# A change to a kernel

A Trainium2 kernel in raw Bass. Each change is traced through the code before it is run; then its result is given, and at the end why.

## The inputs

From the reference program:

~~~python
kernel_name = 'mk_macaron_d1_jaxref_r8_06abbe'
_drawn_inputs = setup_inputs
def setup_inputs(seed: int=0):
    np.random.seed(seed)
    _w = jnp.asarray
    def _L0_attn_setup():
        import jax, jax.numpy as jnp
        import numpy as np
        EMBED = 128
        HEADS = 16
        key = jax.random.key(seed)
        ks = jax.random.split(key, 6)
        N, S = (1, 512)
        half = EMBED // 2
        x = jax.random.normal(ks[0], (N, S, EMBED), dtype=jnp.float32)
        Wq = jax.random.normal(ks[1], (half, half), dtype=jnp.float32) * 0.02
        Wk = jax.random.normal(ks[2], (half, half), dtype=jnp.float32) * 0.02
        Wv = jax.random.normal(ks[3], (half, half), dtype=jnp.float32) * 0.02
        Wo = jax.random.normal(ks[4], (EMBED, half), dtype=jnp.float32) * 0.02
        bo = jnp.zeros((EMBED,), dtype=jnp.float32)
        return {'x': x, 'Wq': Wq, 'Wk': Wk, 'Wv': Wv, 'Wo': Wo, 'bo': bo}
    _L0_attn_in = _L0_attn_setup()
    def _L0_ffn_setup():
        import jax, jax.numpy as jnp
        import numpy as np
        E, TOP_K, D, H = (8, 2, 128, 256)
        B, S = (2, 256)
        key = jax.random.key(seed)
        ks = jax.random.split(key, 10)
        s = 0.02
        return {'x': jax.random.normal(ks[0], (B, S, D), dtype=jnp.float32), 'gate_w': jax.random.normal(ks[1], (E, D), dtype=jnp.float32) * s, 'gate_b': jnp.zeros((E,), dtype=jnp.float32), 'w0': jax.random.normal(ks[2], (E, H, D), dtype=jnp.float32) * s, 'b0': jnp.zeros((E, H), dtype=jnp.float32), 'w1': jax.random.normal(ks[3], (E, H, D), dtype=jnp.float32) * s, 'b1': jnp.zeros((E, H), dtype=jnp.float32), 'w2': jax.random.normal(ks[4], (E, D, H), dtype=jnp.float32) * s, 'b2': jnp.zeros((E, D), dtype=jnp.float32)}
    _L0_ffn_in = _L0_ffn_setup()
    _d = {'L0_attn_x': _L0_attn_in['x'], 'L0_attn_Wq': _L0_attn_in['Wq'], 'L0_attn_Wk': _L0_attn_in['Wk'], 'L0_attn_Wv': _L0_attn_in['Wv'], 'L0_attn_Wo': _L0_attn_in['Wo'], 'L0_attn_bo': _L0_attn_in['bo'], 'L0_ffn_gate_w': _L0_ffn_in['gate_w'], 'L0_ffn_gate_b': _L0_ffn_in['gate_b'], 'L0_ffn_w0': _L0_ffn_in['w0'], 'L0_ffn_b0': _L0_ffn_in['b0'], 'L0_ffn_w1': _L0_ffn_in['w1'], 'L0_ffn_b1': _L0_ffn_in['b1'], 'L0_ffn_w2': _L0_ffn_in['w2'], 'L0_ffn_b2': _L0_ffn_in['b2']}
    _x0 = _d['L0_attn_x']
    _d['L0_attn_x'] = jax.random.normal(jax.random.fold_in(jax.random.key(seed), 1), (16, 256, 128), dtype=_x0.dtype)
    del _x0
    return _d
def setup_inputs(seed=0):
    import zlib
    import numpy as np
    out = dict(_drawn_inputs(seed))
    spreads = {'L0_attn_bo': (0.0, 0.1),
     'L0_ffn_gate_b': (0.0, 0.1),
     'L0_ffn_b0': (0.0, 0.8),
     'L0_ffn_b1': (0.0, 0.8),
     'L0_ffn_b2': (0.0, 0.1)}
    factors = {'L0_attn_Wq': 8.0,
     'L0_attn_Wk': 8.0,
     'L0_attn_Wv': 8.0,
     'L0_attn_Wo': 8.0,
     'L0_ffn_w0': 8.0,
     'L0_ffn_w1': 8.0,
     'L0_ffn_w2': 7.903}
    for name, (base, spread) in spreads.items():
        noise = np.random.default_rng([zlib.crc32(name.encode()), seed]).standard_normal(out[name].shape)
        drawn = base * np.exp(spread * noise) if base else spread * noise
        out[name] = jnp.asarray(drawn.astype(out[name].dtype))
    for name, factor in factors.items():
        out[name] = (out[name] * factor).astype(out[name].dtype)
    return out
~~~

## The kernel

This version passes the check below. Parts that the changes do not touch are left out, as marked.

~~~python
import itertools
from contextlib import ExitStack
import concourse.bass as bass
from concourse import mybir
ALU = mybir.AluOpType
ACT = mybir.ActivationFunctionType
AX = mybir.AxisListType
F32 = mybir.dt.float32
F32R = mybir.dt.float32r
BF16 = mybir.dt.bfloat16
U32 = mybir.dt.uint32
I32 = mybir.dt.int32
P = 128
NB, S = 16, 256
TOKENS = NB * S
TILES = TOKENS // P
E, HID = 8, 256
CH = HID // P
UNITS = E * CH
T = 512
TG = T // P
# ... lines 22 to 29 stand in the diff
LIMITS = TOKENS // SLOTS
def closed(part):
    return part == PARTS - 1 or REGION_OF[part + 1] > REGION_OF[part]
def carried(part):
    return part > 0 and REGION_OF[part - 1] == REGION_OF[part]
def part_blocks(part):
    whole = [i for i in range(part + 1) if REGION_OF[i] == REGION_OF[part]]
    rows, ragged = 2 * T * sum(PART_GROUPS[i] for i in whole), E * (SLOTS - 1)
    earlier = sum(part_blocks(i) for i in whole[:-1])
    return ((rows + ragged) // SLOTS if closed(part) else -(-(rows - ragged) // SLOTS)) - earlier
BLOCKS = tuple(part_blocks(i) for i in range(PARTS))
LISTED = max(BLOCKS)
SPARE = max(sum(n for n, i in zip(BLOCKS, REGION_OF) if i == r) - sum(g for g, i in zip(PART_GROUPS, REGION_OF) if i == r)
            * 2 * T // SLOTS for r in REGION_OF)
ROWS = E * REGION + SPARE * SLOTS
def first_group(part):
# ... lines 46 to 51 stand in the diff
    return g - first_group(REGION_OF.index(REGION_OF[group_part(g)]))
def ends_part(g):
    return g + 1 == first_group(group_part(g) + 1)
def block_part(q):
    part = max(i for i in range(PARTS) if first_block(i) <= q)
    return part, q - first_block(part)
SECOND = PARTS - 2
EARLY = PART_GROUPS[0] + 2
FFN_BLOCKS = (first_block(SECOND), first_block(PARTS) - first_block(SECOND))
# ... lines 61 to 68 left out
for kind, n in dict(iota=E, limit=LIMITS, base=E, upto=E * E, block=LISTED, block_row=LISTED, twice=TILES, dumped=2,
                    piece=E * PIECES).items():
# ... lines 71 to 73 left out
    if value > 0:
        eng.wait_ge(sem, value)
def macaron(nc, x, gate_wT, gate_b, w0T, b0T, w1T, b1T, w2T, b2, wqT, wkT, wvT, woT, bo, out):
    x_dram = x.rearrange("b (p j) d -> p b j d", j=2)
# ... lines 78 to 84 stand in the diff
            return ctx.enter_context(nc.sbuf_tensor(name, shape, dt))
        xs = sb("x_tokens", [P, TILES, P])
        ident = sb("ident", [P, P])
        identb = sb("identb", [P, P], BF16)
        before = sb("before", [P, P], BF16)
# ... lines 90 to 100 left out
        ps = ctx.enter_context(nc.psum_tensor("ps", [P, 8, T], F32))
        const = dict(ident=ident, before=before, ones=ones, gw=gw, gb=gb, neg_half=neg_half, no_rows=no_rows, expert=of_row,
                     **{name: numbers[:, at:at + n] for name, (at, n) in NUMBER_AT.items()})
        route = router(nc, ctx, xs, const, b_table, ps, x_rows)
        blocks = experts(nc, ctx, route, const, (w_table, w2_table, b_table, chosen), ps, x_rows, y_rows, y_tokens)
# ... lines 106 to 118 left out
        def _(pe):
# ... lines 120 to 123 left out
        def _(act):
# ... lines 125 to 128 left out
        def _(pool):
# ... lines 130 to 133 left out
        def _(dve):
# ... lines 135 to 138 left out
        def _(sp):
            first["sp"](sp)
            attn["sp"](sp)
            second["sp"](sp)
def router(nc, c, xs, const, b_table, ps, x_rows):
# ... lines 144 to 149 stand in the diff
        return c.enter_context(nc.sbuf_tensor(f"route_{n}", shape, dt))
    def sem(n):
        return c.enter_context(nc.semaphore(f"route_{n}"))
    stats, mv = sb("stats", [P, TG, 6]), sb("mv", [P, 2, TG, 2])
# ... lines 154 to 157 left out
    top_i, top_f = sb("top_i", [P, TG, E], U32), sb("top_f", [P, TG, 2])
    diff, th = sb("diff", [P, TG]), sb("th", [P, TG])
    pick, prod = sb("pick", [P, GROUPS, 2, TG, E]), sb("prod", [P, 2, TG, E])
# ... lines 161 to 163 left out
    w12, rows = sb("w12", [P, 2, TILES]), sb("rows", [P, 2, 2 * TILES], U32)
    spare = sb("spare", [P, 2])
    over, blocks = sb("over", [P, E, LIMITS]), sb("blocks", [P, E])
    taken, first, ahead = sb("taken", [P, E + 1]), sb("first", [P, 1]), sb("ahead", [P, E])
    within = sb("within", [P, E + 1])
# ... lines 169 to 178 stand in the diff
    xT_ready, xT_done, logits_ready = sem("xT_ready"), sem("xT_done"), sem("logits_ready")
    top_done, diff_ready, index_done, topf_done = sem("top_done"), sem("diff_ready"), sem("index_done"), sem("topf_done")
    tanh_ready, w12_done = sem("tanh_ready"), sem("w12_done")
    match_done, hot_ready, gained_done, run_ready = sem("match_done"), sem("hot_ready"), sem("gained_done"), sem("run_ready")
    pos_ready, prod_done, place_done, rows_ready = sem("pos_ready"), sem("prod_done"), sem("place_done"), sem("rows_ready")
    sent = [sem(f"sent{i}") for i in range(RX)]
    list_step, list_ready, tails_ready = sem("list_step"), sem("list_ready"), sem("tails_ready")
    find_step, found = sem("find_step"), sem("found")
    own_ready, cols_ready, cols_done = sem("own_ready"), sem("cols_ready"), sem("cols_done")
    marked, marks_blank = sem("marked"), sem("marks_blank")
    def bank(g):
        return BANK[g]
    def through(name, g):
        part = group_part(g)
        if name == "positions" and ends_part(g):
# ... lines 194 to 196 left out
    def closed_parts(part):
        return len([i for i in range(part) if closed(i)])
# ... lines 199 to 202 left out
    def blank(eng):
        eng.memset(xn[:, :, :, WEIGHTS:XCOLS], 0.0).then_inc(marks_blank, 1)
        eng.memset(taken[:, E:E + 1], 0.0).then_inc(marks_blank, 1)
        eng.memset(within[:, 0:1], 0.0).then_inc(marks_blank, 1)
    def dve_stats(dve, g):
# ... lines 208 to 217 left out
        nc.vector.tensor_scalar(vare[:, g % 2], mv[:, g % 2, :, 1], EPS, None, ALU.add).then_inc(vare_ready, 1)
    def pool_rstd(pool, g):
        pool.wait_ge(vare_ready, g + 1)
        wait(pool, xn_ready, g - 1)
        nc.gpsimd.tensor_tensor(rstd[:, g % 2], vare[:, g % 2], const["neg_half"][:], ALU.pow).then_inc(rstd_done, 1)
        if by_act(g):
            pool.wait_ge(rstd_done, powers(g) - 2)
            nc.gpsimd.tensor_tensor(lean[:, g % 2], mv[:, g % 2, :, 0], rstd[:, g % 2], ALU.mult).then_inc(rstd_done, 1)
            pool.wait_ge(rstd_done, powers(g) - 1)
            nc.gpsimd.tensor_scalar(lean[:, g % 2], lean[:, g % 2], -1.0, None, ALU.mult).then_inc(rstd_done, 1)
# ... lines 228 to 230 left out
        return sum(3 if by_act(i) else 1 for i in range(g + 1))
# ... lines 232 to 239 left out
    def dve_norm(dve, g):
# ... lines 241 to 243 left out
        for t in range(TG):
            i = nc.vector.tensor_scalar(xn[:, g % RX, t, 0:P], xs[:, tile(g, t), :], mv[:, g % 2, t, 0:1],
                                        rstd[:, g % 2, t:t + 1], ALU.subtract, ALU.mult)
        i.then_inc(xn_ready, 1)
    def pe_transpose(pe, g):
        pe.wait_ge(xn_ready, g + 1)
        for before in [i for i in range(g) if bank(i) == bank(g)][-1:]:
            pe.wait_ge(prod_done, before + 1)
            if ends_part(before):
                part = group_part(before)
# ... lines 254 to 260 stand in the diff
        mm.then_inc(xT_ready, 1)
    def act_xT(act, g):
        act.wait_ge(xT_ready, g + 1)
        wait(act, logits_ready, g)
        nc.scalar.activation(xT[:], ps[:, bank(g), :], ACT.Copy).then_inc(xT_done, 1)
    def pe_logits(pe, g):
        pe.wait_ge(xT_done, g + 1)
        pe.matmul(ps[:, LOGITS[g], 0:TG * E], const["ident"][:], const["gb"][:].unsqueeze(1).broadcast_to([P, TG, E]),
# ... lines 269 to 272 left out
    def dve_top(dve, g):
# ... lines 274 to 282 left out
        nc.vector.tensor_tensor(diff[:], top[:, :, 0], top[:, :, 1], ALU.subtract).then_inc(diff_ready, 1)
# ... lines 284 to 292 left out
    def dve_weights(dve, g):
        dve.wait_ge(tanh_ready, g + 1)
        if g < GROUPS:
            cols = slice(g * TG, (g + 1) * TG)
            nc.vector.tensor_scalar(w12[:, 0, cols], th[:], 0.25, 0.25, ALU.mult, ALU.add)
            nc.vector.tensor_scalar(w12[:, 1, cols], th[:], -0.25, 0.25, ALU.mult, ALU.add).then_inc(w12_done, 1)
        else:
            weights = xn[:, g % RX, :, WEIGHTS:FIRST]
            nc.vector.tensor_scalar(weights[:, :, 0], th[:], 0.25, 0.25, ALU.mult, ALU.add)
            nc.vector.tensor_scalar(weights[:, :, 1], th[:], -0.5, None, ALU.mult).then_inc(w12_done, 1)
    def dve_pick(dve, g):
        dve.wait_ge(topf_done, g + 1)
        at, region = group_at(g), REGION_OF[group_part(g)]
# ... lines 306 to 308 left out
        if g >= GROUPS:
# ... lines 310 to 312 left out
            nc.vector.tensor_copy(marks[:, :, 1:2], const["twice"][:, first:first + TG].unsqueeze(2)).then_inc(marked, 1)
# ... lines 314 to 318 left out
        nc.vector.tensor_tensor(hot[:], pick[:, g % GROUPS, 0], pick[:, g % GROUPS, 1], ALU.add).then_inc(hot_ready, 1)
        dve.wait_ge(hot_ready, g + 1)
        nc.vector.tensor_reduce(gained[:], hot[:].rearrange("p t e -> p e t"), AX.X, ALU.add).then_inc(gained_done, 1)
        dve.wait_ge(gained_done, g + 1)
        nc.vector.tensor_tensor(run[:, (at + 1) % 2], run[:, at % 2], gained[:], ALU.add).then_inc(run_ready, 1)
    def pe_positions(pe, g):
        pe.wait_ge(hot_ready, g + 1)
        at, region = group_at(g), REGION_OF[group_part(g)]
# ... lines 327 to 346 left out
    def positions_read(eng, g):
        eng.wait_ge(prod_done, g + 1)
    def pool_send(pool, g, ts=range(TG)):
# ... lines 350 to 363 left out
    def dve_list(dve, part):
        last, done = first_group(part + 1) - 1, listing(part)
        dve.wait_ge(pos_ready, last + 1)
        total = ps[:, bank(last), 96:96 + E]
        if closed(part):
            nc.vector.tensor_tensor(tail_row[:, part], total, const["base"], ALU.add).then_inc(tails_ready, 1)
        nc.vector.scalar_tensor_tensor(out=over[:], in0=total.unsqueeze(2).broadcast_to([P, E, LIMITS]),
                                       scalar=-0.5 if closed(part) else -float(SLOTS),
                                       in1=const["limit"].unsqueeze(1).broadcast_to([P, E, LIMITS]),
                                       op0=ALU.add, op1=ALU.is_ge).then_inc(list_step, 1)
        dve.wait_ge(list_step, done + 1)
        nc.vector.tensor_reduce(blocks[:], over[:], AX.X, ALU.add).then_inc(list_step, 1)
        done += 2
        if carried(part):
            dve.wait_ge(marks_blank, 3)
            dve.wait_ge(list_step, done)
            nc.vector.tensor_tensor(blocks[:], blocks[:], taken[:, 0:E], ALU.subtract).then_inc(list_step, 1)
            nc.vector.tensor_tensor(ahead[:], taken[:, 1:E + 1], taken[:, 0:E], ALU.subtract).then_inc(list_step, 1)
            done += 2
        dve.wait_ge(list_step, done)
        nc.vector.tensor_tensor(summed[:], blocks[:].unsqueeze(1).broadcast_to([P, E, E]),
                                const["upto"].rearrange("p (a b) -> p a b", b=E), ALU.mult).then_inc(list_step, 1)
        over_before = blocks
        if carried(part):
            nc.vector.tensor_tensor(ahead[:], blocks[:], ahead[:], ALU.subtract).then_inc(list_step, 1)
            over_before, done = ahead, done + 1
            dve.wait_ge(list_step, done + 1)
        nc.vector.tensor_scalar(skip[:], over_before[:], -float(SLOTS), float(REGION), ALU.mult, ALU.add).then_inc(list_step, 1)
        dve.wait_ge(list_step, done + 2)
        nc.vector.tensor_reduce(ends[:], summed[:], AX.X, ALU.add).then_inc(list_step, 1)
    def dve_listed(dve, part):
        n, done = BLOCKS[part], listing(part) + 5 + 3 * carried(part)
        dve.wait_ge(list_step, done)
        nc.vector.tensor_tensor(ended[:, 0:n], ends[:].unsqueeze(1).broadcast_to([P, n, E]),
                                const["block"][:, 0:n].unsqueeze(2).broadcast_to([P, n, E]), ALU.is_le).then_inc(list_step, 1)
        dve.wait_ge(list_step, done + 1)
        nc.vector.tensor_tensor(skips[:, 0:n], ended[:, 0:n], skip[:].unsqueeze(1).broadcast_to([P, n, E]),
                                ALU.mult).then_inc(list_step, 1)
        nc.vector.tensor_reduce(who[:, part, 0:n], ended[:, 0:n], AX.X, ALU.add).then_inc(list_step, 1)
        dve.wait_ge(list_step, done + 3)
        nc.vector.tensor_reduce(start[:, 0:n], skips[:, 0:n], AX.X, ALU.add).then_inc(list_ready, 1)
        nc.vector.tensor_scalar(listed[:, part, 1, 0:n], who[:, part, 0:n], float(E - 1), None, ALU.min).then_inc(list_ready, 1)
        wait(dve, cols_ready, part)
        nc.vector.tensor_scalar(own[:, 0:n], who[:, part, 0:n], const["expert"][:, 0:1], None, ALU.is_equal).then_inc(own_ready, 1)
        dve.wait_ge(list_ready, 3 * part + 2)
        if carried(part):
            nc.vector.scalar_tensor_tensor(out=listed[:, part, 0, 0:n], in0=start[:, 0:n], scalar=first[:, 0:1],
                                           in1=const["block_row"][:, 0:n], op0=ALU.add, op1=ALU.add).then_inc(list_ready, 1)
        else:
            nc.vector.tensor_tensor(listed[:, part, 0, 0:n], start[:, 0:n], const["block_row"][:, 0:n], ALU.add).then_inc(list_ready, 1)
        if not closed(part):
            nc.vector.tensor_scalar(within[:, 1:E + 1], ends[:], float(n), None, ALU.min).then_inc(list_step, 1)
            dve.wait_ge(list_step, done + 4)
            nc.vector.tensor_tensor(taken[:, 0:E], within[:, 1:E + 1], within[:, 0:E], ALU.subtract).then_inc(list_step, 1)
            dve.wait_ge(list_step, done + 5)
            nc.vector.tensor_scalar(first[:], taken[:, 0:1], float(SLOTS), None, ALU.mult).then_inc(list_step, 1)
    def pe_cols(pe, part):
        n = BLOCKS[part]
        pe.wait_ge(own_ready, part + 1)
        for k in range(2 * CH):
            mm = pe.matmul(ps[:, COLS_BANK[part], 128 + k * n:128 + (k + 1) * n], b_table[:, k * P:(k + 1) * P], own[:, 0:n],
                           start=True, stop=True)
        mm.then_inc(cols_ready, 1)
    def act_cols(act, part):
        n = BLOCKS[part]
        act.wait_ge(cols_ready, part + 1)
        nc.scalar.activation(cols[:, part, :, 0:n], ps[:, COLS_BANK[part], 128:128 + 2 * CH * n].rearrange("p (k j) -> p k j", j=n),
# ... lines 431 to 453 stand in the diff
        return bass.IndirectOffsetOnAxis(ap=y_at[:, g, r, t:t + 1], axis=0)
    def starts_of(eng, part, blocks):
        cols = listed[0:1, part, 0, blocks.start:blocks.stop]
        return nc.values_load_multi_w_load_instructions(cols, engines=(eng.engine,), min_val=0, max_val=ROWS - SLOTS,
                                                        skip_runtime_bounds_check_because=COUNTED)[1]
    def experts_of(eng, part, blocks):
        cols = listed[0:1, part, 1, blocks.start:blocks.stop]
        return nc.values_load_multi_w_load_instructions(cols, engines=(eng.engine,), min_val=0, max_val=E - 1,
                                                        skip_runtime_bounds_check_because=COUNTED)[1]
    def tails_of(eng, part, experts):
        eng.wait_ge(tails_ready, closed_parts(part) + 1)
        return nc.values_load_multi_w_load_instructions(tail_row[0:1, part, experts.start:experts.stop], engines=(eng.engine,), min_val=0,
                                                        max_val=E * REGION - SLOTS,
                                                        skip_runtime_bounds_check_because=COUNTED)[1]
    return dict(blank=blank, through=through, act_norm=act_norm, pool_rstd=pool_rstd, dve_stats=dve_stats, dve_norm=dve_norm, pe_transpose=pe_transpose,
                act_xT=act_xT, pe_logits=pe_logits, dve_top=dve_top, act_tanh=act_tanh,
                dve_weights=dve_weights, dve_pick=dve_pick, pe_positions=pe_positions, dve_positions=dve_positions,
                positions_read=positions_read, pool_send=pool_send, dve_list=dve_list, dve_listed=dve_listed, dve_find=dve_find, found=found, pe_cols=pe_cols,
                act_cols=act_cols, col=col, cols_done=cols_done, y_offset=y_offset, all_sent=all_sent, list_ready=list_ready,
                starts_of=starts_of, experts_of=experts_of, tails_of=tails_of, who=who, w12=w12)
def experts(nc, c, route, const, tables, ps, x_rows, y_rows, y_tokens):
    XR, WR, YR, IR = 4, 6, 4, 6
    AT_ONCE = 10
    XT, Y = (4, 5), 6
    AHEAD, Y_LAG = 2, 1
    ONE = FFN_BLOCKS[0]
    w_table, w2_table, b_table, chosen = tables
    def sem(n):
        return c.enter_context(nc.semaphore(f"experts_{n}"))
    tails = sem("tails")
    w_in = [sem(f"w_in{i}") for i in range(WR)]
    x_in, y_out = [sem(f"x_in{i}") for i in range(XR)], [sem(f"y_out{i}") for i in range(YR)]
    y_sent = [sem(f"y_sent{i}") for i in range(YR)]
# ... lines 487 to 496 left out
    def steps(ffn):
        own = range(ffn * ONE, first_block(PARTS) if ffn else ONE)
        return range(own.start - AHEAD, own.stop + Y_LAG + 1), own
    def wait_out(eng, q):
        first = len(range(q % YR, ONE, YR))
        uses = q // YR + 1
        wait(eng, y_out[q % YR], 16 * min(uses, first))
        wait(eng, y_sent[q % YR], 32 * (uses - first))
    def some(q):
        part, at = block_part(q)
# ... lines 507 to 511 left out
        part, js = some(q)
# ... lines 513 to 552 left out
        part, at = block_part(q)
# ... lines 554 to 584 left out
        part, at = block_part(q)
# ... lines 586 to 593 left out
    def dve_to(dve, q):
        n = q - ONE
        part, at = block_part(q)
# ... lines 597 to 604 left out
        nc.vector.tensor_tensor(m["row"][:, q % 2], m["first"][:, q % 2], marks[:, :, 1], ALU.add).then_inc(to_step, 1)
        nc.vector.tensor_tensor(m["more"][:, q % 2], m["first"][:, q % 2], weights[:, :, 1], ALU.mult).then_inc(to_step, 1)
# ... lines 607 to 609 left out
        nc.vector.tensor_tensor(m["weight"][:, q % IR], m["more"][:, q % 2], weights[:, :, 0], ALU.add).then_inc(to_ready, 1)
# ... lines 611 to 616 left out
    def pool_scatter(pool, q):
        pool.wait_ge(y_copied, q + 1)
        pool.wait_ge(to_ready, q - ONE + 1)
        for i in range(2):
            to = bass.IndirectOffsetOnAxis(ap=m["to"][:, q % IR, i:i + 1], axis=0)
            nc.gpsimd.indirect_dma_start(out=y_tokens[:, :], out_offset=to, in_=m["y_tokens"][:, q % YR, i, :],
                                         in_offset=None).then_inc(y_sent[q % YR], 16)
    def sp_starts(sp, q):
        part, js = some(q)
        for j, at in zip(js, route["starts_of"](sp, part, js)):
            start[first_block(part) + j] = at
    def sp_owners(sp, q):
        part, js = some(q)
        for j, e in zip(js, route["experts_of"](sp, part, js)):
            owner[first_block(part) + j] = e
    def rows_of(table, at):
        return table[bass.ds(at, SLOTS), :].rearrange("(p i) d -> p i d", i=2)
    def sp_list(sp, part, quarters=range(4)):
        for n in quarters:
            if n < 2 and closed(part):
                experts = range(n * E // 2, (n + 1) * E // 2)
                for at in route["tails_of"](sp, part, experts):
                    sp.dma_start(rows_of(x_rows[REGION_OF[part] % 2], at), const["no_rows"][:]).then_inc(tails, 16)
# ... lines 640 to 644 left out
    def sp_rows(sp, part):
        route["all_sent"](sp, part)
        if closed(part):
            sp.wait_ge(tails, 16 * E * (REGION_OF[part] + 1))
    def sp_x(sp, q):
        part, at = block_part(q)
# ... lines 651 to 655 left out
        wait(sp, xT_ready, q - XR + 1)
        wait(sp, to_ready, q - XR - ONE + 1)
        sp.dma_start(m["x"][:, q % XR], rows_of(x_rows[REGION_OF[part] % 2], start[q])).then_inc(x_in[q % XR], 16)
        wait(sp, h_ready, CH * (q - WR + 1))
# ... lines 660 to 667 stand in the diff
            sp_y(sp, q - Y_LAG - 1)
        for part, at in lists.items():
            if q - at in range(4):
                sp_list(sp, part, (q - at,))
        starts = [own.start] + [first_block(part) for part in range(1, SECOND) if first_block(part) in own]
        late = [range(n, n + XR) for n in starts]
        for ns in late:
            if q == max(ns.start - AHEAD - 1, own.start - AHEAD):
# ... lines 676 to 680 left out
    def out_to(eng, stop):
# ... lines 682 to 685 left out
def attention(nc, c, xs, ident, identb, wqk, wv, wo, bo_sb,
# ... lines 687 to 689 left out
    KP, KM = 24, 26
# ... lines 691 to 695 left out
    def sb(n, shape, dt=F32):
        return c.enter_context(nc.sbuf_tensor(f"attn_{n}", shape, dt))
    def sem(n):
        return c.enter_context(nc.semaphore(f"attn_{n}"))
    YG, VR = 4, 5
# ... lines 701 to 712 left out
    yg = pt = nm = mp = mT = oT = rsum = otok = oTs = None
# ... lines 714 to 728 left out
    gathered, scaled = [sem(f"gathered{i}") for i in range(YG)], sem("scaled")
# ... lines 730 to 732 left out
    def valid(b):
        return 0 <= b < NB
# ... lines 735 to 765 left out
    def misc_free(eng, s, bank, name):
        before = [u for i in range(-2, s) for u in misc_uses(i, bank)]
# ... lines 768 to 777 left out
    def pe_cols(pe, b, sl, h, kc):
# ... lines 779 to 784 left out
        r, at = divmod(h, HH)
# ... lines 786 to 799 left out
        r, at = divmod(2 * pair + j, HH)
# ... lines 801 to 818 left out
    def pe_xT(pe, b):
        wait(pe, xn_ready, b + 1)
        bank = misc_bank("xT", b)
# ... lines 822 to 832 left out
    def pe_project(pe, b):
        wait(pe, xT_done, b + 1)
        bank = misc_bank("project", b)
# ... lines 836 to 948 left out
    def act_step(act, s, sl):
        for k in range(UR):
# ... lines 951 to 969 left out
            if k == 6 and valid(s + 2):
# ... lines 971 to 974 left out
                route["act_tanh"](act, GROUPS + g)
            if u == UR + 15 and ends_part(GROUPS + g):
                route["act_cols"](act, PARTS - 2)
# ... lines 978 to 990 stand in the diff
        pool.wait_ge(gathered[b % YG], 16 * 4 * (b // YG + 1))
        w = route["w12"][:, :, 2 * b:2 * b + 2].rearrange("p r t -> p t r").unsqueeze(3).broadcast_to([P, 2, 2, P])
        nc.gpsimd.tensor_tensor(y, y, w, ALU.mult).then_inc(scaled, 1)
        pool.wait_ge(scaled, b + 1)
        nc.gpsimd.tensor_tensor(y[:, :, 0], y[:, :, 0], y[:, :, 1], ALU.add).then_inc(summed, 1)
        pool.wait_ge(summed, b + 1)
        nc.gpsimd.tensor_tensor(tiles(b), tiles(b), y[:, :, 0], ALU.add).then_inc(combined, 1)
    def pool_rstd(pool, b):
        pool.wait_ge(vare_ready, b + 1)
        nc.gpsimd.tensor_tensor(rstd[:], vare[:], neg_half[:, 0:2], ALU.pow).then_inc(rstd_done, 1)
        pool.wait_ge(rstd_done, 3 * b + 1)
        nc.gpsimd.tensor_tensor(lean[:], mv[:, :, 0], rstd[:], ALU.mult).then_inc(rstd_done, 1)
        pool.wait_ge(rstd_done, 3 * b + 2)
        nc.gpsimd.tensor_scalar(lean[:], lean[:], -1.0, None, ALU.mult).then_inc(rstd_done, 1)
    def pool_bias(pool, b):
# ... lines 1006 to 1008 left out
        nc.gpsimd.tensor_tensor(tiles(b), tiles(b), bo_sb[:].unsqueeze(1).broadcast_to([P, 2, P]),
                                ALU.add).then_inc(bias_added, 1)
    def pool_piece2(pool, b):
        wait(pool, p1_done, b + 1)
        nc.gpsimd.tensor_tensor(kqp[:, 2, :], rem[:], kqp[:, 1, :], ALU.subtract).then_inc(pieces_ready, 1)
    def pool_slots_init(pool):
        for i in range(4):
            pool.memset(qa[i].bitcast(U32), 0).then_inc(zeroed, 1)
            pool.memset(ka[i].bitcast(U32), 0).then_inc(zeroed, 1)
        for i in range(VR):
            pool.memset(va[i][:, :, :, DH:DH + 1], 1.0).then_inc(v_init, 1)
# ... lines 1020 to 1031 stand in the diff
        if valid(s + 2):
            pool_bias(pool, s + 2)
        if valid(s + 3):
            pool_combine(pool, s + 3)
        if u == 0 and g > 0:
            route["pool_send"](pool, GROUPS + g - 1, range(TG // 2, TG))
        if u == UR and s < NB + 2:
            route["pool_send"](pool, GROUPS + g, range(TG // 2))
# ... lines 1040 to 1042 left out
    def dve_stats(dve, b):
# ... lines 1044 to 1055 left out
        nc.vector.tensor_scalar(vare[:], mv[:, :, 1], EPS, None, ALU.add).then_inc(vare_ready, 1)
    def dve_rem(dve, b):
# ... lines 1058 to 1060 left out
        nc.vector.tensor_tensor(rem[:], ps[:, misc_bank("project", b), 0:S], kqp[:, 0, :], ALU.subtract).then_inc(rem_done, 1)
    def dve_max(dve, b, k):
# ... lines 1063 to 1068 left out
        nc.vector.tensor_reduce(nm[:, qc, 2 * pair:2 * pair + 2],
                                ps[:, SA[(UR * b + k) % len(SA)], :].rearrange("p (j t) -> p j t", t=S),
                                AX.X, ALU.max, negate=True).then_inc(max_done, 1)
    def dve_m(dve, b):
# ... lines 1073 to 1077 left out
        nc.vector.tensor_tensor(mp[:, :, 1, :], nm[:], mp[:, :, 0, :], ALU.subtract).then_inc(m_ready, 1)
    def dve_otok(dve, b, pair):
# ... lines 1080 to 1088 left out
        nc.vector.tensor_tensor(
            otok[:, :, pair * 32:pair * 32 + 32].rearrange("p c (h d) -> p c h d", d=DH), o[:, :, :, 0:DH],
            rsum[:].rearrange("p c g j -> p c (g j)").unsqueeze(3).broadcast_to([P, 2, 2 * NJ, DH]),
            ALU.mult).then_inc(norm_done, 1)
# ... lines 1093 to 1137 left out
    def sp_operands(sp, b, sl):
# ... lines 1139 to 1145 left out
        for r in range(2):
# ... lines 1147 to 1157 left out
            rows = kq_dram[b].rearrange("a i (d h) t -> (a i d) (h t)", d=DH)[5 * DH:5 * DH + KM - at, heads]
# ... lines 1159 to 1219 left out
    def allocate(late):
        nonlocal yg, pt, nm, mp, mT, oT, rsum, otok, oTs
        def sb(n, shape, dt=F32):
            return late.enter_context(nc.sbuf_tensor(f"attn_{n}", shape, dt))
# ... lines 1224 to 1236 left out
        yg = sb("yg", [P, YG, 2, 2, P])
# ... lines 1238 to 1245 left out
    def dve(dve):
        dve.wait_ge(blocks["xT_done"], LAST)
        dve.memset(ps[:, O, :], 0.0).then_inc(o_zero, 1)
        run_steps(dve, dve_step)
    def sp(sp):
        for s in range(NB + 3):
            sp_step(sp, s, s % 4)
        blocks["sp_list"](sp, PARTS - 2)
    return dict(allocate=allocate, x_updated=x_updated, before=dict(pe=pe_before, act=act_before, dve=dve_before, sp=sp_before),
                pe=pe, act=act, pool=pool, dve=dve, sp=sp)
def first_ffn(nc, c, xs, x_dram, const, numbers_i, numbers, identb, tables, dram, attn_weights, x_rows,
              kq_dram, ps, route, blocks, between, attn_loaded, kq_zeroed):
    wqk, wv, wo, bo_sb = attn_weights
    w_table, w2_table, b_table, chosen = tables
# ... lines 1260 to 1268 stand in the diff
        return c.enter_context(nc.semaphore(f"first_{name}"))
    staged_b = sb("staged_b", [P, 2, UNITS])
    biases, rest = sb("biases", [E, BCOLS]), sb("rest", [E, BCOLS])
    pieces = sb("pieces", [E, PIECES, BCOLS], BF16)
    taken, numbered = sb("taken", [P, E]), sb("numbered", [P, E])
    before_f, ones_f = sb("before_f", [P, P]), sb("ones_f", [P, P])
    x_loaded = [sem(f"x{g}_loaded") for g in range(GROUPS)]
# ... lines 1276 to 1293 left out
    def pool_rest(pool):
        pool.wait_ge(bias_step, 2)
        nc.gpsimd.tensor_tensor(rest[:], biases[:], pieces[:, 0], ALU.subtract).then_inc(bias_step, 1)
# ... lines 1297 to 1299 left out
    def pool_last(pool):
        pool.wait_ge(bias_step, 4)
        nc.gpsimd.tensor_tensor(pieces[:, 2], rest[:], pieces[:, 1], ALU.subtract).then_inc(bias_step, 1)
    def x_group(g):
        return xs[:, g * TG:(g + 1) * TG, :].rearrange("p (b j) d -> p b j d", j=2)
    all_steps, own = blocks["steps"](0)
    def program_pe(pe):
# ... lines 1307 to 1319 left out
        for part in range(min(LISTS)):
            route["pe_cols"](pe, part)
        pe.wait_ge(w2_loaded, 32)
        for q in all_steps:
            if q == own.start + 1:
                route["positions_read"](pe, EARLY - 1)
            blocks["pe"](pe, q, own)
            between["pe"](pe, q - own.stop)
            for g, at in TOP.items():
                if q == at - 2:
                    route["pe_transpose"](pe, g)
                if q == at - 1:
# ... lines 1332 to 1339 stand in the diff
        act.dma_start(const["gw"][:], dram["gate_w"]).then_inc(gate_loaded, 16)
        act.dma_start(const["gb"][:], dram["gate_b"].partition_broadcast(P)).then_inc(gate_loaded, 16)
        for i, name in enumerate(("b1", "b0")):
            act.dma_start(staged_b[:, i], dram[name]).then_inc(b_loaded, 16)
# ... lines 1344 to 1357 left out
        for part in range(min(LISTS)):
            route["act_cols"](act, part)
        for q in all_steps:
            blocks["act"](act, q, own)
            between["act"](act, q - own.stop)
            for g, at in TOP.items():
                if q == at - 2:
# ... lines 1365 to 1372 stand in the diff
        nc.gpsimd.memset(before_f[:], 1.0).then_inc(before_step, 1)
        pool.wait_ge(ident_step, 1)
        nc.gpsimd.affine_select(out=ident[:], in_=ident[:], compare_op=ALU.not_equal, fill=1.0, base=0,
                                pattern=[[-1, P]], channel_multiplier=1).then_inc(ident_step, 1)
        pool.wait_ge(const_made, 2)
        route["pool_rstd"](pool, 0)
        pool.wait_ge(before_step, 1)
        nc.gpsimd.affine_select(out=before_f[:], in_=before_f[:], compare_op=ALU.is_gt, fill=0.0, base=0,
                                pattern=[[1, P]], channel_multiplier=-1).then_inc(before_step, 1)
        for kind, pattern, base, step in (("iota", [[1, E]], 0, 0), ("limit", [[SLOTS, LIMITS]], 0, 0),
# ... lines 1383 to 1387 left out
            nc.gpsimd.iota(numbers_i[:, at:at + n], pattern=pattern, base=base, channel_multiplier=step).then_inc(iota_made, 1)
# ... lines 1389 to 1397 left out
    def program_dve(dve):
        nc.vector.memset(const["neg_half"][:], -0.5).then_inc(const_made, 1)
# ... lines 1400 to 1404 left out
        dve.wait_ge(x_loaded[0], 16)
        route["dve_stats"](dve, 0)
        route["dve_norm"](dve, 0)
        dve.wait_ge(x_loaded[1], 16)
# ... lines 1409 to 1412 left out
        nc.vector.tensor_copy(const["before"][:], before_f[:]).then_inc(copies_done, 1)
        dve.wait_ge(const_made, 2)
        nc.vector.tensor_copy(const["ones"][:], ones_f[:]).then_inc(copies_done, 1)
# ... lines 1416 to 1418 left out
        nc.vector.tensor_scalar(const["upto"], const["upto"], 0.0, None, ALU.is_ge).then_inc(upto_done, 1)
        nc.vector.tensor_scalar(const["piece"], const["piece"], 0.0, None, ALU.is_equal).then_inc(upto_done, 1)
        route["dve_norm"](dve, 1)
        dve.wait_ge(x_loaded[2], 16)
        route["dve_stats"](dve, 2)
        for g in range(EARLY):
            route["dve_top"](dve, g)
            if g + 3 < GROUPS:
                dve.wait_ge(x_loaded[g + 3], 16)
# ... lines 1428 to 1433 left out
            if g == 0:
                dve.wait_ge(upto_done, 2)
                nc.vector.tensor_reduce(taken[:], const["piece"].rearrange("p (e i) -> p e i", i=PIECES), AX.X,
                                        ALU.add).then_inc(chosen_made, 1)
                dve.wait_ge(chosen_made, 2)
                nc.vector.tensor_copy(chosen[:], taken[:].unsqueeze(2).broadcast_to([P, E, P])).then_inc(chosen_made, 1)
                nc.vector.tensor_tensor(numbered[:], taken[:], const["iota"], ALU.mult).then_inc(chosen_made, 1)
                dve.wait_ge(chosen_made, 4)
                nc.vector.tensor_reduce(const["expert"][:], numbered[:], AX.X, ALU.add).then_inc(chosen_made, 1)
# ... lines 1443 to 1446 left out
        def pick(q):
# ... lines 1448 to 1450 left out
        for q in all_steps:
# ... lines 1452 to 1455 left out
            for g, at in TOP.items():
                if q == at - 3 and g >= NORMED:
                    route["dve_norm"](dve, g)
                if q == at:
                    route["dve_top"](dve, g)
            for part, at in LISTS.items():
                if q == at:
# ... lines 1463 to 1472 stand in the diff
        for g in range(1, EARLY - 1):
            sp.dma_start(x_group(g), x_dram[:, 2 * g:2 * g + 2]).then_inc(x_loaded[g], 16)
        for i in range(4):
            w, half = divmod(i, 2)
            cols = slice(half * PIECE * HID, (half + 1) * PIECE * HID)
            es = slice(half * PIECE, (half + 1) * PIECE)
            sp.dma_start(w_table[:, es, (W1, W0)[w]:(W1, W0)[w] + HID],
                         dram[("w1", "w0")[w]][:, cols].rearrange("p (e h) -> p e h", h=HID)).then_inc(w_loaded[i], 16)
        for g in range(EARLY - 1, GROUPS):
            sp.dma_start(x_group(g), x_dram[:, 2 * g:2 * g + 2]).then_inc(x_loaded[g], 16)
# ... lines 1483 to 1490 left out
        for rows in x_rows:
            sp.dma_start(rows[E * REGION:ROWS, :].rearrange("(s p i) d -> p s i d", p=P, i=2),
                         no_rows[:].unsqueeze(1).broadcast_to([P, SPARE, 2, XCOLS])).then_inc(zeros_out, 16)
# ... lines 1494 to 1496 left out
            sp.dma_start(b_table[i * E:(i + 1) * E, :], pieces[:, i]).then_inc(bias_in, 16)
        sp.wait_ge(zeros_out, 32)
        for loaded in w_loaded:
# ... lines 1500 to 1506 stand in the diff
    LAST = 2 * GROUPS - 1
    TOP = 1
    SENDS = ((LAST - 1, range(TG), None), (LAST, range(2), 2), (LAST, range(2, TG), 4))
# ... lines 1510 to 1512 left out
    all_steps, own = blocks["steps"](1)
    begin = own.start
    TAKERS = (0, 1, 3, 4, 6, 7), (2, 5)
    def take(sync, eng, engine):
        for n, i in enumerate(TAKERS[engine]):
            sync.wait_ge(y_in[i], 32)
            tokens, given = xs[:, 4 * i:4 * i + 4, :], y[:, 2 * i:2 * i + 2].rearrange("p b t r d -> p r (b t) d")
            eng.tensor_tensor(tokens, tokens, given[:, 0], ALU.add).then_inc(half_done[engine], 1)
            sync.wait_ge(half_done[engine], n + 1)
            eng.tensor_tensor(tokens, tokens, given[:, 1], ALU.add).then_inc(x_done[engine], 1)
    def load(eng, b):
        rows = y_tokens[b * 2 * S:(b + 1) * 2 * S, :].rearrange("(p i) d -> p (i d)", i=4)
        eng.dma_start(y[:, b].rearrange("p t r d -> p (t r d)"), rows).then_inc(y_in[b // 2], 16)
    def store(eng, b):
        engine = 0 if b // 2 in TAKERS[0] else 1
        eng.wait_ge(x_done[engine], TAKERS[engine].index(b // 2) + 1)
# ... lines 1529 to 1556 left out
        for g, tiles, after in SENDS:
            if after is None:
                route["pool_send"](pool, g, tiles)
# ... lines 1560 to 1563 left out
                    route["pool_send"](pool, g, tiles)
        take(pool, nc.gpsimd, 1)
    def program_dve(dve):
# ... lines 1567 to 1569 left out
        def pick(q):
# ... lines 1571 to 1627 left out
~~~

## The check

Each version is built for the chip and then run in the instruction-level simulator with its race detector on. The run must end, and the outputs must be finite and agree with the reference within bounds. A version can fail by a data race, a semaphore race, a deadlock, NaN or inf, wrong values, a read of memory that it has not written, or a refusal by the build. The simulator fills memory that was never written with NaN and refuses most reads of bytes that still belong to an earlier tile. The race detector takes semaphore waits and drains, with what follows from them, as order. Queue order serves between TensorE's matmuls and transposes, except in the row-tile case below; on another engine it does not order a compute instruction's write after an earlier compute instruction's read, whatever the distance. It also counts as data races, when nothing orders them, two engines on one PSUM bank and 32-partition quadrant, reads included; two matmuls from different row tiles of one tiling mode into one bank and quadrant; and two Pool instructions in which different Q7 cores both read or both write the same 16 partitions, the cores being counted from each operand's start partition. A wait on an engine's compute instruction covers its earlier compute instructions. Most reads of SBUF or PSUM bytes last written under another tensor's name are refused, padding included.

## Change 1, to the kernel above

~~~diff
--- before.py
+++ after.py
@@ -22,8 +22,8 @@
 GROUPS = TOKENS // T
 NH, DH, HALF = 16, 4, 64
 EPS = 1e-5
-PART_GROUPS = (3, 5, 6, 2)
-REGION_OF = (0, 1, 2, 2)
+PART_GROUPS = (2, 4, 2, 6, 2)
+REGION_OF = (0, 1, 1, 2, 2)
 PARTS = len(PART_GROUPS)
 SLOTS = 256
 REGION = TOKENS + SLOTS
@@ -46,6 +46,8 @@
     return sum(PART_GROUPS[:part])
 def first_block(part):
     return sum(BLOCKS[:part])
+def region_blocks(region):
+    return sum(n for n, r in zip(BLOCKS, REGION_OF) if r == region)
 def group_part(g):
     return max(i for i in range(PARTS) if first_group(i) <= g)
 def group_at(g):
@@ -78,7 +80,7 @@
     out_dram = out.rearrange("b (p j) d -> p b j d", j=2)
     kq_dram = nc.dram_tensor("kq_pieces", [NB, 4, 2, HALF, S], BF16)
     x_rows = [nc.dram_tensor(f"x_rows{i}", [ROWS, XCOLS], F32) for i in range(2)]
-    y_rows = [nc.dram_tensor(f"y_rows{i}", [BLOCKS[i] * SLOTS, P], F32) for i in range(SECOND)]
+    y_rows = [nc.dram_tensor(f"y_rows{i}", [region_blocks(i) * SLOTS, P], F32) for i in range(REGION_OF[SECOND])]
     y_tokens = nc.dram_tensor("y_tokens", [2 * TOKENS + DUMP, P], F32)
     with ExitStack() as ctx:
         def sb(name, shape, dt=F32):
@@ -144,6 +146,7 @@
     BANK = tuple(6 if g % 2 and g < EARLY else 7 for g in range(GROUPS)) + (6,) * (GROUPS - 1) + (7,)
     LOGITS = BANK[:GROUPS] + (7,) * GROUPS
     COLS_BANK = (0,) + (7,) * (PARTS - 1)
+    COLS_BEFORE = (0, GROUPS - 1, GROUPS, 2 * GROUPS - 1)
     RX = 4
     COUNTED = "an expert is the least of a count and E - 1, and no more rows are counted than a region has"
     def sb(n, shape, dt=F32):
@@ -169,10 +172,11 @@
     summed, ends = sb("summed", [P, E, E]), sb("ends", [P, E])
     ended, skips = sb("ended", [P, LISTED, E]), sb("skips", [P, LISTED, E])
     skip, start, who = sb("skip", [P, E]), sb("start", [P, LISTED]), sb("who", [P, PARTS, LISTED])
-    before, gap = sb("before", [P, E]), sb("gap", [P, E])
-    gaps, moved = sb("gaps", [P, max(PART_GROUPS[:SECOND]) * 2 * TG, E]), sb("moved", [P, max(PART_GROUPS[:SECOND]) * 2 * TG])
+    listed, tail_row = sb("listed", [P, PARTS, 2, LISTED], I32), sb("tail_row", [P, PARTS, E], I32)
+    region_groups = sum(g for g, r in zip(PART_GROUPS, REGION_OF) if r == 1)
+    before, gap = sb("before", [P, E]), sb("gap", [P, 3, E])
+    gaps, moved = sb("gaps", [P, 3, region_groups * 2 * TG, E]), sb("moved", [P, 3, region_groups * 2 * TG])
     y_at = sb("y_at", [P, GROUPS, 2, TG], U32)
-    listed, tail_row = sb("listed", [P, PARTS, 2, LISTED], I32), sb("tail_row", [P, PARTS, E], I32)
     own, cols = sb("own", [P, LISTED], BF16), sb("cols", [P, PARTS, 2 * CH, LISTED])
     bn_done, stats_ready, vare_ready = sem("bn_done"), sem("stats_ready"), sem("vare_ready")
     rstd_done, xn_ready = sem("rstd_done"), sem("xn_ready")
@@ -254,7 +258,7 @@
                 pe.wait_ge(list_step, listing(part) + 1)
                 if closed(part):
                     pe.wait_ge(tails_ready, closed_parts(part) + 1)
-        for part in [i for i in range(group_part(g)) if COLS_BANK[i] == bank(g)][-1:]:
+        for part in [i for i in range(group_part(g)) if COLS_BANK[i] == bank(g) and COLS_BEFORE[i] <= g][-1:]:
             pe.wait_ge(cols_done, part + 1)
         for t in range(TG):
             mm = pe.transpose(ps[:, bank(g), t * P:(t + 1) * P], xn[:, g % RX, t, 0:P], const["ident"][:])
@@ -431,23 +435,55 @@
                              ACT.Copy).then_inc(cols_done, 1)
     def col(part, at, k):
         return cols[:, part, k, at:at + 1]
-    def dve_find(dve, part):
+    def dve_find(dve, region):
+        part = REGION_OF.index(region)
+        two = not closed(part)
+        done = 0 if region == 0 else 4
+        groups = slice(first_group(part), first_group(part + 1 + two))
+        kinds, n = (3 if two else 1), (groups.stop - groups.start) * 2 * TG
         nc.vector.scalar_tensor_tensor(out=before[:], in0=ends[:], scalar=-float(SLOTS), in1=const["base"],
                                        op0=ALU.mult, op1=ALU.add).then_inc(find_step, 1)
-        dve.wait_ge(find_step, 4 * part + 1)
-        nc.vector.scalar_tensor_tensor(out=gap[:], in0=blocks[:], scalar=float(SLOTS), in1=before[:],
+        dve.wait_ge(find_step, done + 1)
+        nc.vector.scalar_tensor_tensor(out=gap[:, 0], in0=blocks[:], scalar=float(SLOTS), in1=before[:],
                                        op0=ALU.mult, op1=ALU.add).then_inc(find_step, 1)
-        groups, n = slice(first_group(part), first_group(part + 1)), PART_GROUPS[part] * 2 * TG
-        dve.wait_ge(find_step, 4 * part + 2)
-        nc.vector.tensor_tensor(gaps[:, 0:n], pick[:, groups].rearrange("p g r t e -> p (g r t) e"),
-                                gap[:].unsqueeze(1).broadcast_to([P, n, E]), ALU.mult).then_inc(find_step, 1)
-        dve.wait_ge(find_step, 4 * part + 3)
-        nc.vector.tensor_reduce(moved[:, 0:n], gaps[:, 0:n], AX.X, ALU.add).then_inc(find_step, 1)
-        dve.wait_ge(find_step, 4 * part + 4)
+        done += 2
+        if two:
+            nc.vector.scalar_tensor_tensor(out=gap[:, 1], in0=within[:, 0:E], scalar=-float(SLOTS), in1=const["base"],
+                                           op0=ALU.mult, op1=ALU.add).then_inc(find_step, 1)
+            nc.vector.scalar_tensor_tensor(out=gap[:, 2], in0=taken[:, 0:E], scalar=float(SLOTS), in1=const["base"],
+                                           op0=ALU.mult, op1=ALU.add).then_inc(find_step, 1)
+            dve.wait_ge(find_step, done + 2)
+            nc.vector.scalar_tensor_tensor(out=before[:], in0=taken[:, 0:E], scalar=float(SLOTS), in1=gap[:, 0],
+                                           op0=ALU.mult, op1=ALU.add).then_inc(find_step, 1)
+            dve.wait_ge(find_step, done + 3)
+            nc.vector.scalar_tensor_tensor(out=gap[:, 0], in0=before[:], scalar=-float(SLOTS * BLOCKS[part]), in1=gap[:, 1],
+                                           op0=ALU.add, op1=ALU.subtract).then_inc(find_step, 1)
+            done += 4
+        dve.wait_ge(find_step, done)
+        nc.vector.tensor_tensor(gaps[:, 0:kinds, 0:n], pick[:, groups].rearrange("p g r t e -> p (g r t) e").unsqueeze(1)
+                                .broadcast_to([P, kinds, n, E]), gap[:, 0:kinds].unsqueeze(2).broadcast_to([P, kinds, n, E]),
+                                ALU.mult).then_inc(find_step, 1)
+        dve.wait_ge(find_step, done + 1)
+        nc.vector.tensor_reduce(moved[:, 0:kinds, 0:n], gaps[:, 0:kinds, 0:n], AX.X, ALU.add).then_inc(find_step, 1)
+        dve.wait_ge(find_step, done + 2)
+        done += 2
         tiles = slice(groups.start * TG, groups.stop * TG)
+        def of_choice(table, r):
+            return table.rearrange("p (g r t) -> p r g t", r=2, t=TG)[:, r]
+        def row(r):
+            return rows[:, r, tiles].rearrange("p (g t) -> p g t", t=TG)
+        if two:
+            late = gaps[:, 0].rearrange("p n e -> p (n e)")[:, 0:n]
+            for r in range(2):
+                nc.vector.scalar_tensor_tensor(out=of_choice(late, r), in0=row(r), scalar=0.0, in1=of_choice(moved[:, 2, 0:n], r),
+                                               op0=ALU.add, op1=ALU.is_ge).then_inc(find_step, 1)
+            dve.wait_ge(find_step, done + 2)
+            nc.vector.tensor_tensor(late, late, moved[:, 0, 0:n], ALU.mult).then_inc(find_step, 1)
+            dve.wait_ge(find_step, done + 3)
+            nc.vector.tensor_tensor(moved[:, 0, 0:n], late, moved[:, 1, 0:n], ALU.add).then_inc(find_step, 1)
+            dve.wait_ge(find_step, done + 4)
         for r in range(2):
-            nc.vector.scalar_tensor_tensor(out=y_at[:, groups, r], in0=rows[:, r, tiles].rearrange("p (g t) -> p g t", t=TG),
-                                           scalar=0.0, in1=moved[:, 0:n].rearrange("p (g r t) -> p r g t", r=2, t=TG)[:, r],
+            nc.vector.scalar_tensor_tensor(out=y_at[:, groups, r], in0=row(r), scalar=0.0, in1=of_choice(moved[:, 0, 0:n], r),
                                            op0=ALU.add, op1=ALU.subtract).then_inc(found, 1)
     def y_offset(tile, r):
         g, t = divmod(tile, TG)
@@ -660,8 +696,9 @@
         sp.dma_start(m["w"][:, q % WR], of_expert(w_table, owner[q], 0, WCOLS)).then_inc(w_in[q % WR], 16)
     def sp_y(sp, q):
         sp.wait_ge(y_copied, q + 1)
-        part, at = block_part(q)
-        sp.dma_start(y_rows[part][at * SLOTS:(at + 1) * SLOTS, :].rearrange("(p i) d -> p i d", i=2),
+        region = REGION_OF[block_part(q)[0]]
+        at = q - first_block(REGION_OF.index(region))
+        sp.dma_start(y_rows[region][at * SLOTS:(at + 1) * SLOTS, :].rearrange("(p i) d -> p i d", i=2),
                      m["y_tokens"][:, q % YR]).then_inc(y_out[q % YR], 16)
     def sp(sp, q, own, lists):
         if q - Y_LAG - 1 in own and q - Y_LAG - 1 < ONE:
@@ -978,13 +1015,13 @@
     def tiles(b):
         return xs[:, 2 * b:2 * b + 2, :]
     def pool_gather(pool, b, t):
-        part = group_part(b // 2)
-        if t == 0 and b == 2 * first_group(part):
-            pool.wait_ge(route["found"], 2 * (part + 1))
-            blocks["out_to"](pool, first_block(part + 1))
+        region = REGION_OF[group_part(b // 2)]
+        if t == 0 and b % 2 == 0 and group_at(b // 2) == 0:
+            pool.wait_ge(route["found"], 2 * (region + 1))
+            blocks["out_to"](pool, first_block(REGION_OF.index(region + 1)))
         wait(pool, combined, b - YG + 1)
         for r in range(2):
-            nc.gpsimd.indirect_dma_start(out=yg[:, b % YG, t, r, :], out_offset=None, in_=y_rows[part][:, :],
+            nc.gpsimd.indirect_dma_start(out=yg[:, b % YG, t, r, :], out_offset=None, in_=y_rows[region][:, :],
                                          in_offset=route["y_offset"](2 * b + t, r)).then_inc(gathered[b % YG], 16)
     def pool_combine(pool, b):
         y = yg[:, b % YG]
@@ -1020,12 +1057,14 @@
     def pool_step(pool, s, sl):
         if valid(s + 1):
             pool_piece2(pool, s + 1)
+        if s == 0:
+            pool_rstd(pool, s + 2)
         if valid(s + 4):
             pool_gather(pool, s + 4, 0)
         g, u = turn(s, 0)
         if u == 0:
             route["pool_rstd"](pool, GROUPS + g)
-        if valid(s + 2):
+        if s > 0 and valid(s + 2):
             pool_rstd(pool, s + 2)
         if valid(s + 4):
             pool_gather(pool, s + 4, 1)
@@ -1260,9 +1299,10 @@
     ident, no_rows = const["ident"], const["no_rows"]
     PIECE = E // 2
     BIAS = 5
-    TOP = {5: 2, 6: 6, 7: 9}
+    TOP = {4: 3, 5: 6, 6: 10, 7: 14}
     LISTS = {group_part(g): at + 2 for g, at in TOP.items() if ends_part(g)}
-    NORMED = 6
+    COLS = {1: (11, GROUPS - 2), 2: (18, GROUPS - 1)}
+    NORMED, LAST_STATS = 5, 4
     def sb(name, shape, dt=F32):
         return c.enter_context(nc.sbuf_tensor(f"first_{name}", shape, dt))
     def sem(name):
@@ -1332,8 +1372,9 @@
                     route["pe_logits"](pe, g)
                 if q == at:
                     route["pe_positions"](pe, g)
-            for part, at in LISTS.items():
-                if q == at + 2:
+            for part, (at, g) in COLS.items():
+                if q == at:
+                    route["positions_read"](pe, g)
                     route["pe_cols"](pe, part)
     def program_act(act):
         act.dma_start(x_group(0), x_dram[:, 0:2]).then_inc(x_loaded[0], 16)
@@ -1365,8 +1406,8 @@
                     route["act_xT"](act, g)
                 if q == at:
                     route["act_tanh"](act, g)
-            for part, at in LISTS.items():
-                if q == at + 3:
+            for part, (at, _) in COLS.items():
+                if q == at:
                     route["act_cols"](act, part)
     def program_pool(pool):
         nc.gpsimd.memset(ident[:], 0.0).then_inc(ident_step, 1)
@@ -1463,10 +1504,13 @@
                     route["dve_list"](dve, part)
                 if q == at + 1:
                     route["dve_listed"](dve, part)
-                if q == at + 2:
-                    route["dve_find"](dve, part)
             if q == 1:
                 route["dve_find"](dve, 0)
+            if q == LISTS[SECOND - 1] + 2:
+                route["dve_find"](dve, 1)
+            if q == LAST_STATS:
+                dve.wait_ge(x_loaded[GROUPS - 1], 16)
+                route["dve_stats"](dve, GROUPS - 1)
             blocks["dve"](dve, q, own, pick)
             between["dve"](dve, q - own.stop)
     def program_sp(sp):
@@ -1500,7 +1544,7 @@
             sp.wait_ge(loaded, 16)
         blocks["sp_list"](sp, 0)
         for q in all_steps:
-            blocks["sp"](sp, q, own, {part: at + 2 for part, at in LISTS.items()})
+            blocks["sp"](sp, q, own, {part: at + 1 + closed(part) for part, at in LISTS.items()})
             between["sp"](sp, q - own.stop)
     return dict(pe=program_pe, act=program_act, pool=program_pool, dve=program_dve, sp=program_sp)
 def second_ffn(nc, c, xs, y, out_dram, y_tokens, route, blocks, x_updated):
~~~

### Trace

1. Hunks in order.
 - `PART_GROUPS`/`REGION_OF` become five parts in three regions. `region_blocks` is new, and `y_rows` is sized per region.
 - `COLS_BEFORE` filters the `cols_done` wait in `pe_transpose`.
 - `gap`, `gaps` and `moved` gain three kinds. `listed` and `tail_row` only move.
 - `dve_find` goes per region, with a two-part branch on `find_step`.
 - `sp_y` and `pool_gather` index by region. `pool_rstd(2)` moves ahead of `pool_gather(4, 0)`.
 - `TOP`, `COLS`, `NORMED` and `LAST_STATS` reschedule groups 4 to 7. The PE, ACT, DVE and SP loops follow.

2. Constants. GROUPS = 8 and E*(SLOTS-1) = 2040.
 - Part 0: (2048+2040)//256 = 15.
 - Part 1, open: ceil((4096-2040)/256) = 9.
 - Part 2: 8184//256 - 9 = 22.
 - Part 3: ceil(4104/256) = 17. Part 4: 39 - 17 = 22.
 - LISTED = 22, SPARE = 7 in every region, SECOND = 3, ONE = 46, EARLY = 4. `y_rows` holds 15 and 31 blocks.
 - LISTS = {1: 8, 2: 16}, so `range(min(LISTS))` still covers part 0 only.

3. Banks. Groups 0 to 7 use 7,6,7,6,7,7,7,7; groups 8 to 14 use 6; group 15 uses 7.
 - Part 0 now ends at group 1, so its total is in bank 6. `pe_transpose(3)` waits on `prod_done` 2, `listing(0) + 1` and `tails_ready` 1, so both readers are done.
 - Expert Y is also bank 6. At q = 1 PE runs `positions_read(pe, EARLY - 1)`, which is `prod_done` 4 and covers group 3.

4. Could bank 7 clash around `pe_cols(1)` at q = 11?
 - Group 6 is transposed at 8, has logits at 9 and positions at 10. Its transpose has group 5 before it, which ends part 1, so it waits for `listing(1) + 1`. DVE issues that in `dve_list(1)`, also at q = 8, while PE has already issued `blocks["pe"]` for that step. No cycle appears.
 - An unfiltered wait would have asked group 6 for `cols_done` 2 before the columns were made. `COLS_BEFORE[1]` = 7 excludes it.
 - `pe_cols(1)` waits `prod_done` 7, so group 6 has been read. Group 7's transpose at q = 12 keeps i = 1 and waits `cols_done` 2, given by ACT at q = 11.
 - `pe_cols(2)` at 18 waits `prod_done` 8, and its `own_ready` 3 follows the DVE reads of the total. Group 8's logits wait `xT_done` 9, an ACT increment issued after `act_cols(2)`.
 - Group 15 scans i in 0..3; entry 3 is 15, giving `cols_done` 4. The tuple is long enough.

5. Stats and norm rings of two. The early loop makes stats 3, 4, 5, 6, and `LAST_STATS` = 4 makes stats 7. Slot 1 of `mv` belongs to group 5, whose norm is at TOP[5]-3 = 3, earlier on DVE. Norm 6 is at 7 and norm 7 at 11, both before their transposes at 8 and 12. Early norm placement and the Pool order of `pool_rstd` and `pool_send` are left out.

6. Is `dve_list(2)` safe in the first FFN now that part 2 is carried?
 - It waits `marks_blank` 3. The caller of `blank` is not printed, so its timing stays open.
 - Steps in `list_step`: 5, or 8 if carried, then 3, plus 3 if open. `listing` is unprinted; it must count an open part 1 too.
 - `taken`, `within` and `first` are written in `dve_listed(1)` at q = 9 and read at 16. Part 2 is closed, so it does not overwrite them before `dve_find(1)` at 18.

7. `find_step` by hand. Region 0 counts 1, 2, gaps 3, moved 4. Region 1 has `done` = 4.
 - `before` is 5 and gap 0 is 6. Gaps 1 and 2 are 7 and 8, waited at 8.
 - The second `before` is 9, waited. The last gap 0 is 10, waited.
 - `gaps` is 11 and `moved` 12, each waited. The two masks are 13 and 14, then 15 and 16, each waited.
 - `moved` is rewritten after region 0's two `found` reads with no `found` wait. The wait for `find_step` 5 follows a later DVE instruction and covers those reads.
 - `late` reuses `gaps[:, 0]` only after `moved` is complete.

8. The values. With S = 256, an early row goes to row - base + S*within, and gap 1 = base - S*within.
 - A late row goes to row - base - S*taken + 9S + S*(ends - blocks). Its move is base + S*taken - 9S - S*ends + S*blocks, which is the second `before` minus 9S.
 - Gap 0 is that less gap 1, so late*gap0 + gap1 is right in both cases.
 - The threshold base + S*taken is gap 2, and `is_ge` puts the first untaken row in the late class. `blocks` is already net of `taken`. All values are small integers, exact in fp32.

9. Shapes. Region 1 has n = 48: out [P,3,48,8], `pick` broadcast over kinds, `gap` over n. Three free dimensions already occur in the `otok` tensor_tensor. `of_choice` gives [P,6,4] against `row(r)` of 24 columns. All operands are SBUF. `gaps` and `moved` together grow by 3744 bytes per partition, partly offset by LISTED falling from 27; the total cannot be formed.

10. `sp_y` for q = 15..45 writes blocks 0..30 of `y_rows[1]`, within 31.
 - `pool_gather(0, 0)` waits `found` 2 and blocks to 15. `pool_gather(4, 0)` waits `found` 4 and blocks to 46; the test `group_at == 0` holds only for groups 0 and 2. Group 6 needs no new wait, since all 46 were waited.

11. Does gating b = 4 at s = 0 make a cycle? Pool now stalls there until block 45 is stored, at SP step 47. The engines run `between` steps up to q - 46 = 1 before that. `pool_piece2(1)` and the moved `pool_rstd(2)` come before the stall. Its wait is `vare_ready` 3, and the `3 * b` counts keep their order. Bias 2 and combine 3 come after the stall. Whether a `between` step waits on them is unprinted.

12. SP. `sp_list(1)` runs at 9..12 and `sp_list(2)` at 18..21. Late starts are 0, 15, 24, with list use at q = 12 and 21. Region 1's tails go out at 18 and 19, and the wait is 16*8*2 = 256, matching two closed regions. The `cols` for parts 1 and 2 are ready at 11 and 18, before blocks 15 and 24.

13. Weighing. No printed line gives a certain failure. Remaining risks are a deadlock through Pool's stall at `pool_gather(4, 0)`, and the unprinted `listing` or `blank`. The riskiest new access is the rewrite of `moved`, `gaps` and `gap` in `dve_find(1)`, closed by `dve.wait_ge(find_step, done + 1)` and its successors. The forecast is a pass.

Verdict before the run: it passes the check (chance of passing: 72 in 100).

### Result

The version passed the check. It also gave the right result on a Trainium2 chip.

## Why change 1 passed

A near version deadlocked:

~~~text
DeadlockException: Deadlock detected!
simulate(): machine quiescent with 15 timeline(s) still parked — deadlock:
  Core 0: ACT waits for PE, PE waits for ACT.
  Core 0: ACT is stuck at I-6739 (EventSemaphore, just before kernel.py:261): route_xT_ready (Sem105) is 6 and must be >= 7. PE I-546 (Matmult, kernel.py:256) would add 1, but comes 3 instructions after I-543, where PE is stuck; 9 more instructions would add to it.
  Core 0: PE is stuck at I-543 (Matmult, kernel.py:256): route_cols_done (Sem131) is 1 and must be >= 2. ACT I-6781 (Activation, kernel.py:426) would add 1, but comes 28 instructions after I-6739, where ACT is stuck; 3 more instructions would add to it.
[cut]
~~~

From that version to this one (the hunks that bear on the fault; 10 others are left out):

~~~diff
--- before.py
+++ after.py
@@ -145,4 +147,5 @@
     LOGITS = BANK[:GROUPS] + (7,) * GROUPS
     COLS_BANK = (0,) + (7,) * (PARTS - 1)
+    COLS_BEFORE = (0, GROUPS - 1, GROUPS, 2 * GROUPS - 1)
     RX = 4
     COUNTED = "an expert is the least of a count and E - 1, and no more rows are counted than a region has"
@@ -251,5 +259,5 @@
                 if closed(part):
                     pe.wait_ge(tails_ready, closed_parts(part) + 1)
-        for part in [i for i in range(group_part(g)) if COLS_BANK[i] == bank(g)][-1:]:
+        for part in [i for i in range(group_part(g)) if COLS_BANK[i] == bank(g) and COLS_BEFORE[i] <= g][-1:]:
             pe.wait_ge(cols_done, part + 1)
         for t in range(TG):
@@ -1239,5 +1302,5 @@
     TOP = {4: 3, 5: 6, 6: 10, 7: 14}
     LISTS = {group_part(g): at + 2 for g, at in TOP.items() if ends_part(g)}
-    COLS = {1: 11, 2: 18}
+    COLS = {1: (11, GROUPS - 2), 2: (18, GROUPS - 1)}
     NORMED, LAST_STATS = 5, 4
     def sb(name, shape, dt=F32):
@@ -1310,6 +1373,7 @@
                 if q == at:
                     route["pe_positions"](pe, g)
-            for part, at in COLS.items():
+            for part, (at, g) in COLS.items():
                 if q == at:
+                    route["positions_read"](pe, g)
                     route["pe_cols"](pe, part)
     def program_act(act):
~~~

The easiest place to break is the `cols_done` wait in `pe_transpose`. With `PART_GROUPS = (2, 4, 2, 6, 2)`, group 6 opens part 2 and sits in bank 7, the bank of `COLS_BANK[1]`. `TOP[6]` is 10, so PE transposes group 6 at q = 8, but it issues `pe_cols(1)` only at q = 11.

The near version's list, without the filter, picks part 1 for group 6 and so waits for `cols_done` 2. Its message shows this. PE is stuck at I-543 with `route_cols_done` at 1, needing 2. ACT is stuck at I-6739 with `route_xT_ready` at 6, needing 7. The ACT increment I-6781 comes 28 instructions after I-6739, so each engine waits for the other.

`COLS_BANK[i] == bank(g) and COLS_BEFORE[i] <= g` removes it, since `COLS_BEFORE[1]` is `GROUPS - 1` = 7. Group 7, transposed at q = 12, keeps the wait, and ACT issues `act_cols(1)` at q = 11.

The opposite hazard, columns written into bank 7 while group 6's positions are still being read there, is held by `positions_read(pe, g)` with g = 6, which is `prod_done` 7. The rule comes from the code and the message: a wait must not precede, in its own queue, the work that its increment depends on.

The trace in hindsight. The forecast was right. Step 4 decided it: it names the unfiltered wait for `cols_done` 2 and closes it with `COLS_BEFORE[1]` = 7. The near run confirms that deadlock.

Step 6 is false in "written in `dve_listed(1)` at q = 9 and read at 16". Only `taken` is read at 16. `first` is read at 17 in `dve_listed(2)`, and `within` at 18 in `dve_find(1)`. The order still holds.

The other numbers recount correctly, among them 46 blocks, `find_step` 16 and 3744 bytes.

Step 5 (early stats), step 6 (`listing`, `blank`), step 9 (space) and step 11 (`between`) rested on left-out lines. The pass settles all four for this build and the simulator, and the correct chip result agrees.

To carry over. When parts are split so that a group's PSUM bank is shared with an earlier part's columns, place each wait in the engine's issue order and check that its increment does not depend on work queued behind it. Where such a wait is dropped, check that the later write to the bank waits for the group's readers instead.
